# A change to a kernel

A Trainium2 kernel in raw Bass. Each change is traced through the code before it is run; then its result is given, and at the end why.

## The inputs

The reference program's inputs, by name, type and shape:

~~~text
x: float32 [8, 256, 512]
ctx_2048: float32 [8, 256, 512]
L0_xattn_Wq: float32 [256, 256]
L0_xattn_bq: float32 [256]
L0_xattn_Wk: float32 [256, 256]
L0_xattn_bk: float32 [256]
L0_xattn_Wv: float32 [256, 256]
L0_xattn_bv: float32 [256]
L0_xattn_Wo: float32 [256, 256]
L0_xattn_bo: float32 [256]
L0_ffn_rms_weight: float32 [512]
L0_ffn_router_w: float32 [512, 8]
L0_ffn_w_gate: float32 [8, 512, 256]
L0_ffn_w_up: float32 [8, 512, 256]
L0_ffn_w_down: float32 [8, 256, 512]
L0_ffn_sw_gate: float32 [512, 256]
L0_ffn_sw_up: float32 [512, 256]
L0_ffn_sw_down: float32 [256, 512]
~~~

## The kernel

This version passes the check below. Parts that the changes do not touch are left out, as marked.

~~~python
from contextlib import ExitStack
import concourse.bass as bass
from concourse import mybir
ALU = mybir.AluOpType
ACT = mybir.ActivationFunctionType
BF16 = mybir.dt.bfloat16
F32 = mybir.dt.float32
I32 = mybir.dt.int32
AX_X = mybir.AxisListType.X
P = 128
B, C, T = 8, 256, 512
HEADS, KCH = 16, 16
SCALE = float(KCH) ** -0.5
HALVES = 2 * B
HH = 8
CT = C // P
TT = T // P
GH = 4
UNITS = HH * TT
STEPS = UNITS // GH
LEAD = 16
MAXBUF = 4
PARTS = 3
Q_PART = (0, 0, 0, 1, 1, 2)
K_PART = (0, 1, 2, 0, 1, 0)
SROWS = KCH * len(Q_PART)
NBUF = 4
LN_EPS, RMS_EPS = 1e-5, 1e-6
E, F, D = 8, 256, T
FT, DT = F // P, D // P
NTILE = B * C // P
TOPK = 2
BLOCKS = NTILE * TOPK + E - 1
GT = 4
def xattn_ffn_kernel(nc, x, ctxt, wq, bq, wk, bk, wv, bv, wo, bo, rms_w, router_w, w_gate, w_up, w_down,
# ... lines 36 to 38 left out
    parts_dram = nc.dram_tensor("parts_dram", [NBUF, 2, PARTS, P, T], BF16, kind="Internal").ap()
    den_dram = nc.dram_tensor("den_dram", [HH, T], F32, kind="Internal").ap()
    rec_dram = nc.dram_tensor("rec_dram", [HH, T], F32, kind="Internal").ap()
    num_dram = nc.dram_tensor("num_dram", [HH // GH, GH, KCH, T], F32, kind="Internal").ap()
    blocks_in = nc.dram_tensor("blocks_in", [BLOCKS, P, D], F32, kind="Internal").ap()
    blocks_out = nc.dram_tensor("blocks_out", [BLOCKS, P, D], F32, kind="Internal").ap()
# ... lines 45 to 47 left out
    rows_dram = nc.dram_tensor("rows_dram", [NBUF, PARTS, HH * TT, P], BF16, kind="Internal").ap()
    with ExitStack() as outer:
        def sem(name):
            return outer.enter_context(nc.semaphore(name))
        def sb(name, shape, dt=F32, stack=outer):
            return stack.enter_context(nc.sbuf_tensor(name, shape, dt))
# ... lines 54 to 56 left out
        stats = sb("stats", [P, B * CT, 6])
        mv = sb("mv", [P, B * CT, 2])
        rstd = sb("rstd", [P, B * CT])
        rs_a = sb("rs_a", [P, B * CT])
        rs_b = sb("rs_b", [P, B * CT])
        rstd2 = sb("rstd2", [P, B * CT])
        pv_raw = sb("pv_raw", [P, 2, HH // GH, T])
        attn = sb("attn", [P, 2, CT, T])
# ... lines 65 to 74 left out
        def asb(name, shape, dt=F32):
            return sb(name, shape, dt, attn_ctx)
        def aps(name, shape, dt=F32):
            return attn_ctx.enter_context(nc.psum_tensor(name, shape, dt))
# ... lines 79 to 108 left out
        bo_ready = sem("bo_ready")
        var_ready = sem("var_ready")
        std_ready = sem("std_ready")
        rstd_ready = sem("rstd_ready")
# ... lines 113 to 139 left out
        den_loaded = sem("den_loaded")
        den_inverted = sem("den_inverted")
        rec_written = sem("rec_written")
        rec_loaded = sem("rec_loaded")
        num_written = sem("num_written")
        num_loaded = sem("num_loaded")
        attn_ready = sem("attn_ready")
        y_ready = sem("y_ready")
        stats_ready = sem("stats_ready")
        x1_ready = sem("x1_ready")
        OUT_UNITS = (22, 23, 26, 28)
        LOOP_SLOTS = 4
        LOOPS = 3
        sp_wait_reg = [nc.sync.alloc_register(f"sp_wait{i}") for i in range(2)]
        def sync_wait(sp, *waits):
            for (_, value), reg in zip(waits, sp_wait_reg):
                if not isinstance(value, int):
                    sp.reg_mov(reg, value)
            for (sem, value), reg in zip(waits, sp_wait_reg):
                if isinstance(value, int):
                    sp.wait_ge(sem, value)
                else:
                    sp.wait_ge(zeros_ready, 1)
                    sp.wait_ge(sem, reg)
        def slots(eng, slot, tail, own=None):
            slot(0, 0, False)
            with eng.Fori(0, LOOPS) as it:
                for s0 in range(1, 1 + LOOP_SLOTS):
                    if own is None:
                        slot(s0, it, True)
                        continue
                    eng.reg_mov(own[s0 % 2], it)
                    slot(s0, eng.snap(own[s0 % 2], min_val=0, max_val=LOOPS - 1), True)
            for s in range(1 + LOOP_SLOTS * LOOPS, HALVES):
                slot(s, 0, False)
            tail(HALVES, 0, False)
        def at(per_slot, first, it):
            return first + per_slot * LOOP_SLOTS * it
        X1_START = CT + 1
        ATTN_START = 1
        LAST = CT * (B - 1)
        count = {"step": 0}
        def score_bank(s0, u):
            if s0 < HALVES - 1:
                return st_ps[:, u % 2, :], 2
            banks = MAXBUF + 2
            bank = st_ps[:, u % banks, :] if u % banks < 2 else smax_ps[:, u % banks - 2, :]
            return bank, 2 if u < 2 else banks if u >= banks else 0
        def denominators(sp, n0, it):
            sync_wait(sp, (pv_copied, at(2, 2 * n0 + 2, it)))
            sp.dma_start(den_dram.rearrange("(g j) t -> j g t", j=GH), pv_raw[KCH:P:32, n0 % 2, :, :]).then_inc(den_written, 16)
            for j in range(GH):
                sp.dma_start(num_dram[:, j].rearrange("g k t -> k g t"),
                             pv_raw[32 * j:32 * j + KCH, n0 % 2, :, :]).then_inc(num_written, 16)
            sync_wait(sp, (den_written, at(16, 16 * (n0 + 1), it)))
            sp.dma_start(den[:, :], den_dram.rearrange("h (q r) -> (h q) r", r=HH * T // P)
                         ).then_inc(den_loaded, 16)
            sync_wait(sp, (num_written, at(16 * GH, 16 * GH * (n0 + 1), it)),
                      (x1_ready, at(1, X1_START + CT * (n0 // 2 - 1), it)))
            sp.dma_start(attn[:, n0 // 2 % 2, n0 % 2, :],
                         num_dram.rearrange("g j k t -> (g j k) t")).then_inc(num_loaded, 16)
            sync_wait(sp, (den_inverted, at(1, n0 + 1, it)), (attn_ready, at(1, ATTN_START + n0, it)))
            sp.dma_start(rec_dram.rearrange("h (q r) -> (h q) r", r=HH * T // P), den[:, :]
                         ).then_inc(rec_written, 16)
            sync_wait(sp, (rec_written, at(16, 16 * (n0 + 1), it)))
            sp.dma_start(recip[:, :], rec_dram.rearrange("h (o t) -> h o t", o=1).broadcast_to([HH, KCH, T])
                         ).then_inc(rec_loaded, 16)
        def project_out(pe, s0, o, kt, bank, it):
            b0 = s0 // 2 - 1
            if kt == 0 and o == 0:
                pe.wait_ge(attn_ready, at(1, ATTN_START + 2 * (b0 + 1), it))
                pe.wait_ge(nm_copied, at(1, min(s0 + 2, HALVES), it))
            if kt == 0 and (not isinstance(it, int) or b0 > 0 or o > 0):
                pe.wait_ge(x1_ready, at(1, X1_START + 2 * b0 + o, it))
            mm = nc.tensor.matmul(bank, w_o[:, kt, o * P:(o + 1) * P], attn[:, b0 % 2, kt, :],
                                  start=(kt == 0), stop=(kt == CT - 1))
            if kt == CT - 1:
                mm.then_inc(y_ready, 1)
        def chained(dve, ins):
            count["step"] += 1
            ins.then_inc(dve_step, 1)
            dve.wait_ge(dve_step, count["step"])
        def row_stats(dve, lo, hi):
            for b in range(lo // CT, hi // CT):
                dve.wait_ge(x_loaded[b], 16)
                for t in range(CT * b, CT * (b + 1)):
                    last = nc.vector.bn_stats(stats[:, t, :], x_sb[:, t, :])
            chained(dve, last)
        def row_variance(dve, lo, hi):
            for t in range(lo, hi):
                last = nc.vector.bn_aggr(mv[:, t, :], stats[:, t, :])
            chained(dve, last)
            nc.vector.tensor_scalar(rs_a[:, lo:hi], mv[:, lo:hi, 1], LN_EPS, None, ALU.add).then_inc(var_ready, 1)
        def row_rstd(dve, lo, hi, i, dst):
            dve.wait_ge(std_ready, i + 1)
            chained(dve, nc.vector.reciprocal(rs_b[:, lo:hi], rs_b[:, lo:hi]))
            chained(dve, nc.vector.tensor_tensor(rs_a[:, lo:hi], rs_a[:, lo:hi], rs_b[:, lo:hi], ALU.mult))
            chained(dve, nc.vector.tensor_tensor(rs_a[:, lo:hi], rs_a[:, lo:hi], rs_b[:, lo:hi], ALU.mult))
            chained(dve, nc.vector.tensor_scalar(rs_a[:, lo:hi], rs_a[:, lo:hi], -0.5, 1.5, ALU.mult, ALU.add))
            chained(dve, nc.vector.tensor_tensor(dst[:, lo:hi], rs_a[:, lo:hi], rs_b[:, lo:hi], ALU.mult))
        def row_scale(dve, lo, hi, i):
            row_variance(dve, lo, hi)
            row_rstd(dve, lo, hi, i, rstd)
            chained(dve, nc.vector.tensor_tensor(rs_a[:, lo:hi], mv[:, lo:hi, 1], rstd[:, lo:hi], ALU.mult))
            chained(dve, nc.vector.tensor_tensor(rs_a[:, lo:hi], rs_a[:, lo:hi], rstd[:, lo:hi], ALU.mult))
            nc.vector.tensor_scalar(rs_a[:, lo:hi], rs_a[:, lo:hi], RMS_EPS, None, ALU.add).then_inc(var_ready, 1)
            row_rstd(dve, lo, hi, i + 1, rstd2)
            chained(dve, nc.vector.tensor_tensor(rstd[:, lo:hi], rstd[:, lo:hi], rstd2[:, lo:hi], ALU.mult))
        def invert(dve, n0, it):
            dve.wait_ge(den_loaded, at(16, 16 * (n0 + 1), it))
            nc.vector.reciprocal(den[:, :], den[:, :]).then_inc(den_inverted, 1)
        def divide(dve, n0, it):
            dve.wait_ge(rec_loaded, at(16, 16 * (n0 + 1), it))
            dve.wait_ge(num_loaded, at(16, 16 * (n0 + 1), it))
            half = attn[:, n0 // 2 % 2, n0 % 2, :]
            nc.vector.tensor_tensor(half, half, recip[:, :], ALU.mult).then_inc(attn_ready, 1)
        def residual(dve, s0, o, bank, it):
            b0 = s0 // 2 - 1
            dve.wait_ge(y_ready, 2 * b0 + o + 1 + 4 * it)
            t = CT * b0 + o + 2 * CT * it
            nc.vector.scalar_tensor_tensor(out=x_sb[:, t, :], in0=bank, scalar=bo_all[:, o:o + 1],
                                           in1=x_sb[:, t, :], op0=ALU.add, op1=ALU.add).then_inc(x1_ready, 1)
        def std(act, lo, hi, i):
            act.wait_ge(var_ready, i + 1)
            nc.scalar.activation(rs_b[:, lo:hi], rs_a[:, lo:hi], ACT.Sqrt).then_inc(std_ready, 1)
        with nc.Block() as block:
            @block.sync
            def _(sp):
                sp.dma_start(x_sb[:, 0:CT, :], x_t[0]).then_inc(x_loaded[0], 16)
                for i, w in enumerate((wk, wq, wv, wo)):
                    sp.dma_start(w_raw[:, i, :, :], w.rearrange("(o p) c -> p o c", p=P)).then_inc(w_loaded, 16)
                for i, bias in enumerate((bk, bq)):
                    for o in range(CT):
                        sp.dma_start(bqk[:, i, o:o + 1],
                                     bias[P * o:P * (o + 1)].rearrange("(h k o) -> k h o", k=KCH, o=1),
                                     allow_slow_non_contiguous=True).then_inc(b_loaded, 16)
                sp.dma_start(bo_col[:, :], bo.rearrange("(o p) -> p o", p=P),
                             allow_slow_non_contiguous=True).then_inc(b_loaded, 16)
                sp.dma_start(bv_col[:, :], bv.rearrange("(o p) -> p o", p=P),
                             allow_slow_non_contiguous=True).then_inc(b_loaded, 16)
                for b in range(1, B):
                    sp.dma_start(x_sb[:, CT * b:CT * b + CT, :], x_t[b]).then_inc(x_loaded[b], 16)
                def write_parts(n0, it):
                    for i in range(2):
                        sync_wait(sp, (low_ready, at(2, 2 * n0 + i + 1, it)))
                        sp.dma_start(parts_dram[n0 % NBUF, i].rearrange("s p t -> p s t"),
                                     parts[:, i, :, :]).then_inc(parts_written[i], 16)
                def load_stacks(n0, it):
                    if not (isinstance(it, int) and n0 < NBUF):
# ... lines 289 to 298 left out
                def rows(n0, it):
                    sync_wait(sp, (nm_parts_ready, at(1, n0 + 1, it)))
                    sp.dma_start(rows_dram[n0 % NBUF].rearrange("s r t -> r s t"),
                                 nm_parts[:, :, :]).then_inc(rows_written, 16)
                    sync_wait(sp, (rows_written, at(16, 16 * (n0 + 1), it)))
                    sp.dma_start(q_stack[n0 % NBUF][SROWS:SROWS + PARTS, :, :],
                                 rows_dram[n0 % NBUF].rearrange("s (h j) t -> s h (j t)", h=HH)
                                 ).then_inc(rows_loaded[n0 % NBUF], 16)
# ... lines 307 to 317 left out
                def slot(s0, it, loop):
                    if loop or s0 > 0:
                        denominators(sp, s0 - 1, it)
                    if loop or s0 + 3 < HALVES:
                        write_parts(s0 + 3, it)
                    if loop or s0 + 1 < HALVES:
                        rows(s0 + 1, it)
                    if loop or s0 + 3 < HALVES:
                        load_stacks(s0 + 3, it)
                slots(sp, slot, lambda *a: None)
            @block.gpsimd
            def _(pool):
# ... lines 330 to 336 left out
                def ones(i):
                    nc.gpsimd.memset(k_stack[i][SROWS:SROWS + PARTS, :, :], 1.0).then_inc(ones_ready, 1)
                    pool.wait_ge(ones_ready, 2 * i + 1)
                    nc.gpsimd.memset(v_t[i][:, :, :, KCH:32], 1.0).then_inc(ones_ready, 1)
                    pool.wait_ge(ones_ready, 2 * i + 2)
                ones(0)
                ones(1)
                def split(n0, it):
                    for i in range(2):
                        pool.wait_ge(high_ready, at(2, 2 * n0 + i + 1, it))
                        nc.gpsimd.tensor_tensor(rest[:, i, :], qk32[:, i, :], parts[:, i, 0, :],
                                                ALU.subtract).then_inc(mid_rest_ready, 1)
                        pool.wait_ge(mid_ready, at(2, 2 * n0 + i + 1, it))
                        nc.gpsimd.tensor_tensor(parts[:, i, 2, :], rest[:, i, :], parts[:, i, 1, :],
                                                ALU.subtract).then_inc(low_ready, 1)
# ... lines 352 to 357 left out
                def load_c(n0, it):
                    b0 = n0 // 2
                    pool.wait_ge(v_ready, at(1, n0 - 2, it))
                    nc.gpsimd.dma_start(c_sb[:, b0 % 2, :, :], c_t[b0 + 2 * it]).then_inc(c_loaded[b0 % 2], 16)
                def clear_blocks(s0, it):
                    if s0 == 1:
                        pool.wait_ge(zeros_ready, 1)
                    for k in range(3):
                        nc.gpsimd.dma_start(blocks_in[3 * (s0 - 1) + k + 3 * LOOP_SLOTS * it], zeros[:, :]
                                     ).then_inc(zeroed, 16)
                def slot(s0, it, loop):
                    if s0 % 2 == 1 and (loop or s0 + 3 < HALVES):
                        load_c(s0 + 3, it)
                    if loop or s0 + 3 < HALVES:
                        split(s0 + 3, it)
                    if loop or 0 < s0 <= BLOCKS // 3:
                        clear_blocks(s0, it)
                slots(pool, slot, lambda *a: None)
                pool.wait_ge(zeroed, 16 * BLOCKS)
            @block.scalar
            def _(act):
                def qk_bias(n0, i, it):
                    act.wait_ge(qk_ready, at(2, 2 * n0 + i + 1, it))
                    if not (isinstance(it, int) and n0 == 0):
                        act.wait_ge(mid_rest_ready, at(2, 2 * n0 + i - 1, it))
                    nc.scalar.activation(qk32[:, i, :], proj_ps[:, :], ACT.Identity,
                                         bias=bqk[:, i, n0 % 2:n0 % 2 + 1]).then_inc(qk32_ready, 1)
                def v_copy(n0, it):
                    act.wait_ge(v_ready, at(1, n0 + 1, it))
                    if not (isinstance(it, int) and n0 < NBUF):
                        act.wait_ge(pv_done, at(STEPS, STEPS * (n0 - NBUF + 1), it))
                    nc.scalar.activation(v_t[n0 % NBUF][:, :, :, 0:KCH],
                                         proj_ps[:, :].rearrange("p (s h k) -> p s h k", s=TT, k=KCH),
                                         ACT.Copy).then_inc(vt_copied, 1)
                std(act, 0, CT, 0)
                act.wait_ge(b_loaded, 16 * 6)
                for n in range(3):
                    qk_bias(n, 0, 0)
                    qk_bias(n, 1, 0)
                    v_copy(n, 0)
                    if n == 1:
                        std(act, CT, B * CT, 1)
                def pv_copy(g0, it):
                    act.wait_ge(pv_done, at(STEPS, STEPS // 2 * (g0 + 1), it))
                    if g0 % 2 == 0 and g0 >= 2:
                        act.wait_ge(den_written, at(16, 16 * (g0 // 2), it))
                        act.wait_ge(num_written, at(16 * GH, 16 * GH * (g0 // 2), it))
                    nc.scalar.activation(pv_raw[:, g0 // 2 % 2, g0 % 2, :], pv_ps[:, :], ACT.Copy).then_inc(pv_copied, 1)
                def slot(s0, it, loop):
                    proj = loop or s0 + 3 < HALVES
                    for u in range(UNITS):
                        act.wait_ge(st_ready, at(UNITS, UNITS * s0 + u + 1, it))
                        k0 = STEPS * s0 + u // GH
                        if u % GH == 0 and (loop or k0 >= 2):
                            act.wait_ge(pv_done, at(STEPS, k0 - 1, it))
                        nc.scalar.activation(probs[:, k0 % 2, u % GH, :], score_bank(s0, u)[0],
                                             ACT.Exp, scale=SCALE).then_inc(exp_done, 1)
                        if u == 2 and (loop or s0 > 0):
                            pv_copy(2 * s0 - 1, it)
                        if u == (20 if s0 == HALVES - 1 else 18):
                            pv_copy(2 * s0, it)
                        if s0 == HALVES - 1 and u in (4, 8):
                            std(act, 0, LAST, 2 + u // 8)
                        if proj and u in (3, 9):
                            qk_bias(s0 + 3, u // 9, it)
                        if proj and u == 16:
                            v_copy(s0 + 3, it)
                slots(act, slot, lambda s0, it, loop: pv_copy(2 * s0 - 1, it))
            @block.tensor
            def _(pe):
                pe.wait_ge(zeros_ready, 1)
                for _ in range(4):
                    nc.tensor.matmul(pv_ps[:, :], zeros[:, 0:P], zeros[:, :], start=True, stop=True)
                pe.wait_ge(ident_ready, 2)
                pe.wait_ge(w_loaded, 16 * 4)
                for i in range(4):
                    for o in range(CT):
                        for kt in range(CT):
                            mm = nc.tensor.transpose(smax_ps[:, i, kt * C + o * P:kt * C + (o + 1) * P],
                                                     w_raw[:, i, o, kt * P:(kt + 1) * P], ident[:, :])
                    mm.then_inc(wt_ready, 1)
                pe.wait_ge(wt_copied, 4)
                pe.wait_ge(b_loaded, 16 * 6)
                for o in range(CT):
                    for kt in range(CT):
                        mm = nc.tensor.matmul(pv_ps[:, o:o + 1], w_o[:, kt, o * P:(o + 1) * P], bv_col[:, kt:kt + 1],
                                              start=(kt == 0), stop=(kt == CT - 1))
                mm.then_inc(bo_ready, 1)
                def project_qk(n0, i, kt, it):
                    if kt == 0 and i == 0:
                        pe.wait_ge(c_loaded[(n0 // 2) % 2], 16 * (n0 // 4 + 1) + 16 * it)
                        if n0 >= 4 and n0 % 2 == 0:
                            pe.wait_ge(x1_ready, at(1, X1_START + n0 - 4, it))
                        elif n0 >= 3:
                            pe.wait_ge(nm_copied, at(1, n0 - 2, it))
                        elif n0 >= 1:
                            pe.wait_ge(vt_copied, n0)
                    elif kt == 0:
                        pe.wait_ge(qk32_ready, at(2, 2 * n0 + 1, it))
                        pe.wait_ge(xn_ready, n0 // 2 + 1 + 2 * it)
                    src = c_sb[:, (n0 // 2) % 2, :, :] if i == 0 else xn
                    mm = nc.tensor.matmul(proj_ps[:, :], w_t[:, i, kt, (n0 % 2) * P:(n0 % 2) * P + P],
                                          src[:, kt, :], start=(kt == 0), stop=(kt == CT - 1))
                    if kt == CT - 1:
                        mm.then_inc(qk_ready, 1)
                def project_v(n0, st, it):
                    if st == 0:
                        pe.wait_ge(qk32_ready, at(2, 2 * n0 + 2, it))
                    for kt in range(CT):
                        mm = nc.tensor.matmul(proj_ps[:, st * P:(st + 1) * P],
                                              c_sb[:, (n0 // 2) % 2, kt, st * P:(st + 1) * P],
                                              w_t[:, 2, kt, (n0 % 2) * P:(n0 % 2) * P + P],
                                              start=(kt == 0), stop=(kt == CT - 1))
                    if st == TT - 1:
                        mm.then_inc(v_ready, 1)
                def max_pass(n0, u, it):
                    n0s = n0 % NBUF
                    if u == 0:
                        pe.wait_ge(stack_loaded[n0s], 16 * 2 * PARTS * (n0 // NBUF + 1) + 16 * 2 * PARTS * it)
                    i0 = UNITS * n0 + u
                    if not isinstance(it, int) or i0 >= MAXBUF:
                        pe.wait_ge(max_done, at(UNITS, i0 - MAXBUF + 1, it))
                    tt = u % TT
                    nc.tensor.matmul(smax_ps[:, u % MAXBUF, :], q_stack[n0s][0:SROWS, u // TT, tt * P:(tt + 1) * P],
                                     k_stack[n0s][0:SROWS, u // TT, :], start=True, stop=True).then_inc(s_ready, 1)
                def turn_max(n0, it):
                    pe.wait_ge(vt_copied, at(1, min(n0 + 3, HALVES), it))
                    if n0 >= HALVES - 2:
                        pe.wait_ge(x1_ready, X1_START + HALVES - 4)
                        pe.wait_ge(nm_copied, n0)
                    pe.wait_ge(max_done, at(UNITS, UNITS * (n0 + 1), it))
                    nc.tensor.transpose(proj_ps[0:UNITS, 0:P], negmax[:, n0 % 2, :], ident[:, :]).then_inc(nm_turned, 1)
# ... lines 490 to 516 left out
                def project(n0):
                    for i in range(2):
                        for kt in range(CT):
                            project_qk(n0, i, kt, 0)
                    for st in range(TT):
                        project_v(n0, st, 0)
# ... lines 523 to 555 left out
                def tail(s0, it, loop):
                    pv(STEPS * s0 - 1, it)
                slots(pe, slot, tail, [pe.alloc_register(f"round{i}") for i in range(2)])
            @block.vector
            def _(dve):
                def normalize(b0, it):
                    if not (isinstance(it, int) and b0 == 0):
                        dve.wait_ge(qk_ready, at(2, 2 * (2 * b0 - 1) + 2, it))
                    for ct in range(CT):
                        t = CT * b0 + ct + 2 * CT * it
                        last = nc.vector.tensor_scalar(xn[:, ct, :], x_sb[:, t, :], mv[:, t, 0:1], rstd[:, bass.ds(t, 1)],
                                                       ALU.subtract, ALU.mult)
                    last.then_inc(xn_ready, 1)
                def high(n0, i, it):
                    dve.wait_ge(qk32_ready, at(2, 2 * n0 + i + 1, it))
                    if not (isinstance(it, int) and n0 == 0):
                        dve.wait_ge(parts_written[i], at(16, 16 * n0, it))
                    nc.vector.tensor_copy(parts[:, i, 0, :], qk32[:, i, :]).then_inc(high_ready, 1)
                def mid(n0, i, it):
                    dve.wait_ge(mid_rest_ready, at(2, 2 * n0 + i + 1, it))
                    nc.vector.tensor_copy(parts[:, i, 1, :], rest[:, i, :]).then_inc(mid_ready, 1)
                def maxima(n0, u, it):
                    dve.wait_ge(s_ready, at(UNITS, UNITS * n0 + u + 1, it))
                    if u == 0 and (not isinstance(it, int) or n0 >= 2):
                        dve.wait_ge(nm_turned, at(1, n0 - 1, it))
                    nc.vector.tensor_reduce(negmax[:, n0 % 2, u:u + 1], smax_ps[:, u % MAXBUF, :],
                                            AX_X, ALU.max, negate=True).then_inc(max_done, 1)
# ... lines 583 to 598 left out
                row_stats(dve, 0, CT)
                row_variance(dve, 0, CT)
                row_rstd(dve, 0, CT, 0, rstd)
                normalize(0, 0)
                for i in range(4):
# ... lines 604 to 610 left out
                dve.wait_ge(bo_ready, 1)
                nc.vector.tensor_tensor(bo_all[:, :], bo_col[:, :], pv_ps[:, 0:CT], ALU.add).then_inc(x1_ready, X1_START)
                row_stats(dve, CT, 3 * CT)
                high(0, 0, 0)
# ... lines 615 to 621 left out
                row_stats(dve, 6 * CT, B * CT)
                row_variance(dve, CT, B * CT)
                high(1, 1, 0)
                mid(1, 1, 0)
                row_rstd(dve, CT, B * CT, 1, rstd)
                normalize(1, 0)
                for u in range(UNITS):
                    maxima(0, u, 0)
                    if u in (5, 13):
                        high(2, u // 13, 0)
                    if u in (8, 16):
                        mid(2, u // 16, 0)
                max_parts(0, 0)
                for u in range(LEAD):
                    maxima(1, u, 0)
                def row_stats_of(s0, o, it):
                    t = CT * (s0 // 2 - 1) + o + 2 * CT * it
                    dve.wait_ge(x1_ready, X1_START + 2 * (s0 // 2 - 1) + o + 1 + 4 * it)
                    nc.vector.bn_stats(stats[:, bass.ds(t, 1), :], x_sb[:, bass.ds(t, 1), :]).then_inc(stats_ready, 1)
                def slot(s0, it, loop):
                    outs = s0 % 2 == 0 and s0 > 0
                    proj = loop or s0 + 3 < HALVES
                    for u in range(UNITS):
                        n0 = s0 + 1 + (u + LEAD) // UNITS
                        if loop or n0 < HALVES:
                            maxima(n0, (u + LEAD) % UNITS, it)
                        if u == 1 and s0 % 2 == 1 and (loop or s0 + 3 < HALVES):
                            normalize((s0 + 3) // 2, it)
                        if proj and u in (4, 10):
                            high(s0 + 3, u // 10, it)
                        if proj and u in (7, 13):
                            mid(s0 + 3, u // 13, it)
                        if u == 8 and (loop or s0 > 0):
                            invert(dve, s0 - 1, it)
                        if u == 17 and (loop or s0 > 0):
                            divide(dve, s0 - 1, it)
                        if u == 19 and (loop or s0 + 1 < HALVES):
                            max_parts(s0 + 1, it)
                        if outs and u in (24, 29):
                            residual(dve, s0, u // 29, proj_ps[:, :], it)
                        if outs and u in (26, 31):
                            row_stats_of(s0, u // 31, it)
                        if s0 == HALVES - 1 and u == 0:
                            dve.wait_ge(stats_ready, LAST)
                            row_scale(dve, 0, LAST, 2)
                slots(dve, slot, lambda *a: None)
        attn_ctx.close()
        token_ctx = ExitStack()
        def tsb(name, shape, dt=F32):
            return sb(name, shape, dt, token_ctx)
        def tps(name, shape, dt=F32):
            return token_ctx.enter_context(nc.psum_tensor(name, shape, dt))
        w_gu = tsb("w_gu", [P, E, DT, 2 * F])
        GROUPS = NTILE // GT
        GLEN = DT * GT * P
        PER = E // GROUPS
        stretch = tsb("stretch", [P, 2 * GROUPS * GLEN])
        h_all = stretch[:, GROUPS * GLEN:].rearrange("p (t d) -> p t d", d=D)
        w_dn = stretch[:, GLEN:(GROUPS + 1) * GLEN].rearrange("p (e a d) -> p e a d", e=E, a=FT)
        def ht_of(g):
            g = (g + 1) % GROUPS
            return stretch[:, g * GLEN:(g + 1) * GLEN].rearrange("p (a s) -> p a s", a=DT)
        silu_g = attn[:, 0, :, :]
        h_in = attn[:, 1, :, :]
        sh_act = pv_raw
        act_gu = zeros[:, 0:F]
        act_t = zeros[:, F:2 * F].rearrange("p (a t) -> p a t", a=FT)
        y_sb = [rms_bc, recip]
        h_t = sh_act[:, 1, :, :].rearrange("p r (a t) -> p r a t", a=DT)
        NR = 8
        rt = tsb("rt", [P, NR, NTILE, E])
        small = tsb("small", [P, 16, NTILE])
        blk = tsb("blk", [P, 48, E])
        blk_e = tsb("blk_e", [P, 64])
        blk_i = tsb("blk_i", [P, 64], I32)
        slot_i = tsb("slot_i", [P, 2, NTILE], I32)
        iota_i = tsb("iota_i", [P, 64], I32)
        iota = tsb("iota", [P, 64])
        rank = tsb("rank", [P, E])
        chosen = tsb("chosen", [P, NTILE, E], BF16)
        before = tsb("before", [P, P], BF16)
        ones_bf = tsb("ones_bf", [P, P], BF16)
        tr_ps = tps("tr_ps", [P, 2, D])
        lg_ps = tps("lg_ps", [P, NTILE, E])
        cnt_ps = tps("cnt_ps", [P, 2, NTILE, E])
        big_ps = tps("big_ps", [P, 4, 2 * F])
# ... lines 708 to 742 left out
        GOT = (NTILE - GT) // TOPK
# ... lines 744 to 746 left out
        def pairs(eng, step, n):
            rounds = (n - 4) // 2
            for t in range(3):
                step(t, 0)
            with eng.Fori(0, rounds) as it:
                step(3, it)
                step(4, it)
            for t in range(3 + 2 * rounds, n):
                step(t, 0)
        OUT_AFTER = GT - 1
        def inner(k0, lag, it):
            return k0 >= lag or not isinstance(it, int)
        with nc.Block() as block:
# ... lines 760 to 766 left out
                def load_down(g):
                    if g < GROUPS - 1:
                        sync_wait(sp, (shgu_ready, FT * (g + 1)))
                    else:
                        sync_wait(sp, (scattered_first, 16 * TOPK * GT))
                    for e in range(PER * g, PER * (g + 1)):
                        sp.dma_start(w_dn[:, e, :, :], w_down[e].rearrange("(a p) d -> p a d", p=P)).then_inc(wdn_loaded, 16)
                def load(k0, it):
                    src = blocks_in[k0 + 2 * it]
                    if inner(k0, 2, it):
                        sync_wait(sp, (in_turned, k0 - 1 + 2 * it))
                    sp.dma_start(h_in[:, k0 % 2, :], src).then_inc(in_loaded[k0 % 2], 16)
# ... lines 779 to 792 left out
            @block.gpsimd
            def _(pool):
                nc.gpsimd.iota(iota_i[:, :], [[1, 64]], base=0, channel_multiplier=0).then_inc(const_ready, 1)
                nc.gpsimd.memset(ones_bf[:, :], 1.0).then_inc(const_ready, 1)
                pool.wait_ge(const_ready, 2)
                nc.gpsimd.affine_select(out=before[:, :], in_=ones_bf[:, :], compare_op=ALU.is_ge, fill=0.0,
                                        base=-1, pattern=[[1, P]], channel_multiplier=-1).then_inc(const_ready, 1)
                pool.wait_ge(h_ready, NTILE)
                pool.wait_ge(slots_ready, 1)
                for t in range(NTILE):
                    for c in range(TOPK):
                        nc.gpsimd.indirect_dma_start(
                            rows_in, bass.IndirectOffsetOnAxis(ap=slot_i[:, c, t:t + 1], axis=0),
                            h_all[:, t, :], None).then_inc(scattered_first if t < GT else scattered, 16)
                for i in range(2):
                    pool.wait_ge(y_stored[i], 16 * ((BLOCKS + 1 - i) // 2))
                pool.wait_ge(scattered, 16 * TOPK * (NTILE - GT))
                for t in range(NTILE):
                    if t >= GOT:
                        pool.wait_ge(mixed, t - GOT + 1)
                    for c in range(TOPK):
                        nc.gpsimd.indirect_dma_start(
                            h_all[:, GT + TOPK * (t % GOT) + c, :], None, rows_out,
                            bass.IndirectOffsetOnAxis(ap=slot_i[:, c, t:t + 1], axis=0)).then_inc(got[c][t % GOT], 16)
            @block.scalar
            def _(act):
                def turn_h(t):
                    act.wait_ge(h_turned, t + 1)
                    dst = ht_of(t // GT)[:, :, t % GT * P:(t % GT + 1) * P]
                    nc.scalar.activation(dst, tr_ps[:, t % 2, :].rearrange("p (a t) -> p a t", a=DT),
                                         ACT.Copy).then_inc(ht_ready, 1)
                def silu(j):
                    act.wait_ge(shgu_ready, j + 1)
                    if j >= 2:
                        act.wait_ge(shact_ready, j - 1)
                    nc.scalar.activation(silu_g[:, j % 2, :], big_ps[:, 2 * (j % 2), :], ACT.Silu).then_inc(shsilu_done, 1)
                for t in range(NTILE):
                    turn_h(t)
                    if t == GT - 1:
                        silu(0)
                    if t in (GT, GT + 1):
                        std(act, LAST, NTILE, 4 + t - GT)
                act.wait_ge(gap_ready, 1)
                nc.scalar.activation(small[:, 3, :], small[:, 2, :], ACT.Exp).then_inc(egap_ready, 1)
                for j in range(1, FT * (GROUPS - 1)):
                    silu(j)
                for e in range(PER * 2, PER * 3):
                    act.dma_start(w_dn[:, e, :, :], w_down[e].rearrange("(a p) d -> p a d", p=P)).then_inc(wdn_loaded, 16)
                def turn_in(k0, it):
                    act.wait_ge(in_turned, k0 + 1 + 2 * it)
                    if inner(k0, 2, it):
                        act.wait_ge(gu_ready, k0 - 1 + 2 * it)
                    nc.scalar.activation(h_t[:, k0 % 2, :, :], tr_ps[:, k0 % 2, :].rearrange("p (a t) -> p a t", a=DT),
                                         ACT.Copy).then_inc(inT_ready, 1)
                def y_copy(k0, it):
                    act.wait_ge(dn_ready, k0 + 1 + 2 * it)
                    if inner(k0, 2, it):
                        act.wait_ge(y_stored[k0 % 2], 16 * (k0 // 2) + 16 * it)
                    nc.scalar.activation(y_sb[k0 % 2][:, :], y_ps[:, k0 % 2, :], ACT.Copy).then_inc(y_copied, 1)
                    act.wait_ge(y_copied, k0 + 1 + 2 * it)
                    act.dma_start(blocks_out[k0 + 2 * it], y_sb[k0 % 2][:, :]).then_inc(y_stored[k0 % 2], 16)
                turn_in(0, 0)
                def step(k0, it):
                    act.wait_ge(gu_ready, k0 + 1 + 2 * it)
                    if k0 >= 1:
                        act.wait_ge(act_ready, k0 + 2 * it)
                    else:
                        act.wait_ge(shact_ready, FT * (GROUPS - 1))
                    nc.scalar.activation(silu_g[:, 0, 0:F], gu_ps[:, 0:F], ACT.Silu).then_inc(silu_done, 1)
                    if k0 + 1 < BLOCKS:
                        turn_in(k0 + 1, it)
                    if k0 >= 1:
                        y_copy(k0 - 1, it)
                pairs(act, step, BLOCKS)
                y_copy(BLOCKS - 1, 0)
                act.wait_ge(act_ready, BLOCKS)
                for j in range(FT * (GROUPS - 1), FT * GROUPS):
                    silu(j)
            @block.tensor
            def _(pe):
                def logits(t):
                    pe.wait_ge(ht_ready, t + 1)
                    for a in range(DT):
                        mm = nc.tensor.matmul(lg_ps[:, t, :], ht_of(t // GT)[:, a, t % GT * P:(t % GT + 1) * P], w_rt[:, a, :],
                                              start=(a == 0), stop=(a == DT - 1))
                    mm.then_inc(lg_ready, 1)
                def turn_h(t):
                    pe.wait_ge(h_ready, t + 1)
                    if t == OUT_AFTER + 1:
                        pe.wait_ge(x1_ready, X1_START + NTILE)
                    elif t >= 2:
                        pe.wait_ge(ht_ready, t - 1)
                    for a in range(DT):
                        mm = nc.tensor.transpose(tr_ps[:, t % 2, a * P:(a + 1) * P], h_all[:, t, a * P:(a + 1) * P],
                                                 ident[:, :])
                    mm.then_inc(h_turned, 1)
# ... lines 889 to 913 left out
                def out_last(o):
                    pe.wait_ge(ht_ready, OUT_AFTER + 1)
                    for kt in range(CT):
                        project_out(pe, HALVES, o, kt, tr_ps[:, o, :], 0)
# ... lines 918 to 942 left out
                def turn_in(k0, it):
                    pe.wait_ge(in_loaded[k0 % 2], 16 * (k0 // 2 + 1) + 16 * it)
                    if inner(k0, 2, it):
                        pe.wait_ge(inT_ready, k0 - 1 + 2 * it)
                    else:
                        pe.wait_ge(shared_added, 2 * GT - 1 + k0)
                    for a in range(DT):
                        mm = nc.tensor.transpose(tr_ps[:, k0 % 2, a * P:(a + 1) * P], h_in[:, k0 % 2, a * P:(a + 1) * P],
                                                 ident[:, :])
                    mm.then_inc(in_turned, 1)
                def down(k0, expert, it):
                    pe.wait_ge(actT_ready, k0 + 1 + 2 * it)
                    if inner(k0, 2, it):
                        pe.wait_ge(y_copied, k0 - 1 + 2 * it)
                    for a in range(FT):
                        mm = nc.tensor.matmul(y_ps[:, k0 % 2, :], act_t[:, a, :], w_dn[:, bass.ds(expert, 1), a, :],
                                              start=(a == 0), stop=(a == FT - 1))
                    mm.then_inc(dn_ready, 1)
                def turn_act(k0, it):
                    pe.wait_ge(act_ready, k0 + 1 + 2 * it)
                    if k0 >= 1:
                        pe.wait_ge(actT_ready, k0 + 2 * it)
                    for a in range(FT):
                        mm = nc.tensor.transpose(at_ps[:, a, :], act_gu[:, a * P:(a + 1) * P], ident[:, :])
                    mm.then_inc(act_turned, 1)
                expert_reg = [pe.alloc_register(f"expert_reg{i}") for i in range(2)]
                def load_expert(k0, it):
                    pe.reg_load(expert_reg[k0 % 2], blk_i[0:1, bass.ds(k0 + 2 * it, 1)])
                def expert_of(k0):
                    return pe.snap(expert_reg[k0 % 2], min_val=0, max_val=E - 1)
# ... lines 973 to 986 left out
                    mm.then_inc(gu_ready, 1)
                    if k0 + 1 < BLOCKS:
                        turn_in(k0 + 1, it)
                    if k0 >= 1:
                        down(k0 - 1, expert_of(k0 - 1), it)
                    if k0 + 1 < BLOCKS:
                        load_expert(k0 + 1, it)
                pairs(pe, step, BLOCKS)
                turn_act(BLOCKS - 1, 0)
                down(BLOCKS - 1, expert_of(BLOCKS - 1), 0)
                for t in range(2 * GT, 3 * GT):
                    shared_down(t)
                pe.wait_ge(act_ready, BLOCKS)
                pe.wait_ge(actT_ready, BLOCKS)
                shared_gates(6)
                pe.wait_ge(y_copied, BLOCKS)
                shared_gates(7)
                for t in range(3 * GT, NTILE):
                    shared_down(t)
            @block.vector
            def _(dve):
                V = nc.vector
                def make_h(t):
                    V.scalar_tensor_tensor(out=h_all[:, t, :], in0=x_sb[:, t, :], scalar=mv[:, t, 0:1], in1=rms_bc[:, :],
                                           op0=ALU.subtract, op1=ALU.mult).then_inc(h_part, 1)
                    dve.wait_ge(h_part, t + 1)
                    V.tensor_scalar(h_all[:, t, :], h_all[:, t, :], rstd[:, t:t + 1], None, ALU.mult).then_inc(h_ready, 1)
                def shared_act(j):
                    g, c = j // FT, j % FT
                    dve.wait_ge(shsilu_done, j + 1)
                    if g >= 2:
                        dve.wait_ge(shdn_ready, GT * (g - 1))
                    V.tensor_tensor(sh_act[:, g % 2, c, :], silu_g[:, j % 2, :], big_ps[:, 2 * (j % 2) + 1, :],
                                    ALU.mult).then_inc(shact_ready, 1)
                def shared_add(t):
                    dve.wait_ge(shdn_ready, t + 1)
                    V.tensor_tensor(x_sb[:, t, :], x_sb[:, t, :], tr_ps[:, t % 2, :], ALU.add).then_inc(shared_added, 1)
                dve.wait_ge(shared_loaded, 16 * 5)
                for t in range(8):
                    make_h(t)
                invert(dve, HALVES - 1, 0)
                for t in range(8, LAST):
                    make_h(t)
                divide(dve, HALVES - 1, 0)
                dve.wait_ge(num_written, 16 * GH * HALVES)
                shared_act(0)
                dve.wait_ge(const_ready, 3)
                chained(dve, V.tensor_copy(iota[:, :], iota_i[:, :]))
                chained(dve, V.tensor_scalar(rank[:, :], iota[:, 0:E], -1.0, float(E), ALU.mult, ALU.add))
                for o in range(CT):
                    residual(dve, HALVES, o, tr_ps[:, o, :], 0)
                    dve.wait_ge(x1_ready, X1_START + LAST + o + 1)
                    chained(dve, V.bn_stats(stats[:, LAST + o, :], x_sb[:, LAST + o, :]))
                row_scale(dve, LAST, NTILE, 4)
                for t in range(LAST, NTILE):
                    make_h(t)
                def by_expert(ap):
                    return ap.rearrange("p (t o) -> p t o", o=1).broadcast_to([P, NTILE, E])
                def by_tile(ap):
                    return ap.rearrange("p (o e) -> p o e", o=1).broadcast_to([P, NTILE, E])
                def pick(dst, logit, top):
                    chained(dve, V.tensor_reduce(top, logit, AX_X, ALU.max))
                    chained(dve, V.tensor_tensor(dst, logit, by_expert(top), ALU.is_equal))
                    chained(dve, V.tensor_tensor(dst, dst, by_tile(rank[:, :]), ALU.mult))
                    chained(dve, V.tensor_reduce(small[:, 4, :], dst, AX_X, ALU.max))
                    chained(dve, V.tensor_tensor(dst, dst, by_expert(small[:, 4, :]), ALU.is_equal))
                LG, M1, M2, LG2, TOT, PA, PB, POS = (rt[:, i, :, :] for i in range(8))
                dve.wait_ge(lg_ready, NTILE)
                chained(dve, V.tensor_copy(LG, lg_ps[:, :, :]))
                pick(M1, LG, small[:, 0, :])
                chained(dve, V.scalar_tensor_tensor(out=LG2, in0=M1, scalar=-3.0e38, in1=LG, op0=ALU.mult, op1=ALU.add))
                pick(M2, LG2, small[:, 1, :])
                V.tensor_tensor(chosen[:, :, :], M1, M2, ALU.add).then_inc(chosen_ready, 1)
                V.tensor_tensor(small[:, 2, :], small[:, 1, :], small[:, 0, :], ALU.subtract).then_inc(gap_ready, 1)
                dve.wait_ge(cnt_ready, 1)
                chained(dve, V.tensor_copy(TOT, cnt_ps[:, 1, :, :]))
                src, dst = TOT, PA
                for s in (1, 2, 4, 8):
                    V.tensor_copy(dst[:, 0:s, :], src[:, 0:s, :])
                    chained(dve, V.tensor_tensor(dst[:, s:NTILE, :], src[:, s:NTILE, :], src[:, 0:NTILE - s, :], ALU.add))
                    src, dst = dst, (PB if dst is PA else PA)
                run = src
                total = run[:, NTILE - 1, :]
                chained(dve, V.tensor_scalar(blk_e[:, 0:NTILE], iota[:, 0:NTILE], float(P), None, ALU.mult))
                chained(dve, V.tensor_tensor(blk[:, 0:NTILE, :],
                                             total.rearrange("p (o e) -> p o e", o=1).broadcast_to([P, NTILE, E]),
                                             blk_e[:, 0:NTILE].rearrange("p (t o) -> p t o", o=1).broadcast_to([P, NTILE, E]),
                                             ALU.is_gt))
                nb, na, spare = blk[:, 45, :], blk[:, 46, :], blk[:, 47, :]
                chained(dve, V.tensor_reduce(nb, blk[:, 0:NTILE, :].rearrange("p t e -> p e t"), AX_X, ALU.add))
                src, dst = nb, na
                for s in (1, 2, 4):
                    V.tensor_copy(dst[:, 0:s], src[:, 0:s])
                    chained(dve, V.tensor_tensor(dst[:, s:E], src[:, s:E], src[:, 0:E - s], ALU.add))
                    src, dst = dst, (spare if dst is na else na)
                ends, first = src, dst
                chained(dve, V.tensor_tensor(first, ends, nb, ALU.subtract))
                chained(dve, V.tensor_scalar(first, first, float(P), None, ALU.mult))
                chained(dve, V.tensor_tensor(POS, run, TOT, ALU.subtract))
                chained(dve, V.tensor_tensor(POS, POS, by_tile(first), ALU.add))
                chained(dve, V.tensor_tensor(POS, POS, cnt_ps[:, 0, :, :], ALU.add))
                for c, m in enumerate((M1, M2)):
                    chained(dve, V.tensor_tensor(LG, m, POS, ALU.mult))
                    chained(dve, V.tensor_reduce(small[:, 8 + c, :], LG, AX_X, ALU.add))
                V.tensor_copy(slot_i[:, :, :], small[:, 8:10, :]).then_inc(slots_ready, 1)
                shared_act(1)
                shared_act(2)
                dve.wait_ge(egap_ready, 1)
                chained(dve, V.tensor_scalar(small[:, 4, :], small[:, 3, :], 1.0, None, ALU.add))
                chained(dve, V.reciprocal(small[:, 6, :], small[:, 4, :]))
                chained(dve, V.tensor_tensor(small[:, 7, :], small[:, 3, :], small[:, 6, :], ALU.mult))
                chained(dve, V.tensor_tensor(blk[:, 0:BLOCKS, 0:E - 1],
                                             iota[:, 0:BLOCKS].rearrange("p (t o) -> p t o", o=1).broadcast_to([P, BLOCKS, E - 1]),
                                             ends[:, 0:E - 1].rearrange("p (o e) -> p o e", o=1).broadcast_to([P, BLOCKS, E - 1]),
                                             ALU.is_ge))
                chained(dve, V.tensor_reduce(blk_e[:, 0:BLOCKS], blk[:, 0:BLOCKS, 0:E - 1], AX_X, ALU.add))
                V.tensor_copy(blk_i[:, 0:BLOCKS], blk_e[:, 0:BLOCKS]).then_inc(blocks_ready, 1)
                shared_act(3)
# ... lines 1105 to 1108 left out
                def turn_copy(k0, it):
                    dve.wait_ge(act_turned, k0 + 1 + 2 * it)
                    if k0 >= 1:
                        dve.wait_ge(dn_ready, k0 + 2 * it)
                    V.tensor_copy(act_t[:, :, :], at_ps[:, :, :]).then_inc(actT_ready, 1)
                def step(k0, it):
                    if k0 >= 1:
                        turn_copy(k0 - 1, it)
                    dve.wait_ge(silu_done, k0 + 1 + 2 * it)
                    if k0 >= 1:
                        dve.wait_ge(act_turned, k0 + 2 * it)
                    V.tensor_tensor(act_gu[:, :], silu_g[:, 0, 0:F], gu_ps[:, F:2 * F], ALU.mult).then_inc(act_ready, 1)
                pairs(dve, step, BLOCKS)
                turn_copy(BLOCKS - 1, 0)
                def mix(t):
                    dve.wait_ge(shared_added, t + 1)
                    for c in range(TOPK):
                        dve.wait_ge(got[c][t % GOT], 16 * (t // GOT + 1))
                        done = V.scalar_tensor_tensor(out=x_sb[:, t, :], in0=h_all[:, GT + TOPK * (t % GOT) + c, :],
                                                      scalar=small[:, 6 + c, t:t + 1], in1=x_sb[:, t, :],
                                                      op0=ALU.mult, op1=ALU.add)
                        if c == 0:
                            chained(dve, done)
                        else:
                            done.then_inc(mixed, 1)
# ... lines 1134 to 1147 left out
_INS = [n for n in (
# ... lines 1149 to 1151 left out
def kernel(**inputs):
# ... lines 1153 to 1157 left out
    for name in _INS:
        a = np.ascontiguousarray(inputs[name])
        arrays[f"in_{name}"] = a
        args.append(nc.dram_tensor(f"in_{name}", a.shape, mybir.dt.from_np(a.dtype), kind="ExternalInput").ap())
    args.append(nc.dram_tensor("out_0", (B, C, T), F32, kind="ExternalOutput").ap())
# ... lines 1163 to 1166 left out
~~~

## The check

Each version is built for the chip and then run in the instruction-level simulator with its race detector on. The run must end, and the outputs must be finite and agree with the reference within bounds. A version can fail by a data race, a semaphore race, a deadlock, NaN or inf, wrong values, a read of memory that it has not written, or a refusal by the build. The simulator fills memory that was never written with NaN and refuses most reads of bytes that still belong to an earlier tile.

## Change 1, to the kernel above

~~~diff
--- before.py
+++ after.py
@@ -178,6 +178,7 @@
         X1_START = CT + 1
         ATTN_START = 1
         LAST = CT * (B - 1)
+        EARLY = LAST - CT
         count = {"step": 0}
         def score_bank(s0, u):
             if s0 < HALVES - 1:
@@ -416,8 +417,8 @@
                             pv_copy(2 * s0 - 1, it)
                         if u == (20 if s0 == HALVES - 1 else 18):
                             pv_copy(2 * s0, it)
-                        if s0 == HALVES - 1 and u in (4, 8):
-                            std(act, 0, LAST, 2 + u // 8)
+                        if s0 == HALVES - 2 and u in (4, 8):
+                            std(act, 0, EARLY, 2 + u // 8)
                         if proj and u in (3, 9):
                             qk_bias(s0 + 3, u // 9, it)
                         if proj and u == 16:
@@ -661,9 +662,9 @@
                             residual(dve, s0, u // 29, proj_ps[:, :], it)
                         if outs and u in (26, 31):
                             row_stats_of(s0, u // 31, it)
-                        if s0 == HALVES - 1 and u == 0:
-                            dve.wait_ge(stats_ready, LAST)
-                            row_scale(dve, 0, LAST, 2)
+                        if s0 == HALVES - 2 and u == 0:
+                            dve.wait_ge(stats_ready, EARLY)
+                            row_scale(dve, 0, EARLY, 2)
                 slots(dve, slot, lambda *a: None)
         attn_ctx.close()
         token_ctx = ExitStack()
@@ -831,7 +832,7 @@
                     if t == GT - 1:
                         silu(0)
                     if t in (GT, GT + 1):
-                        std(act, LAST, NTILE, 4 + t - GT)
+                        std(act, EARLY, NTILE, 4 + t - GT)
                 act.wait_ge(gap_ready, 1)
                 nc.scalar.activation(small[:, 3, :], small[:, 2, :], ACT.Exp).then_inc(egap_ready, 1)
                 for j in range(1, FT * (GROUPS - 1)):
@@ -1025,7 +1026,7 @@
                 for t in range(8):
                     make_h(t)
                 invert(dve, HALVES - 1, 0)
-                for t in range(8, LAST):
+                for t in range(8, EARLY):
                     make_h(t)
                 divide(dve, HALVES - 1, 0)
                 dve.wait_ge(num_written, 16 * GH * HALVES)
@@ -1037,8 +1038,9 @@
                     residual(dve, HALVES, o, tr_ps[:, o, :], 0)
                     dve.wait_ge(x1_ready, X1_START + LAST + o + 1)
                     chained(dve, V.bn_stats(stats[:, LAST + o, :], x_sb[:, LAST + o, :]))
-                row_scale(dve, LAST, NTILE, 4)
-                for t in range(LAST, NTILE):
+                dve.wait_ge(stats_ready, LAST)
+                row_scale(dve, EARLY, NTILE, 4)
+                for t in range(EARLY, NTILE):
                     make_h(t)
                 def by_expert(ap):
                     return ap.rearrange("p (t o) -> p t o", o=1).broadcast_to([P, NTILE, E])
~~~

### Trace

1. Hunks in order.
- Constants: `EARLY = LAST - CT`. LAST = 2·7 = 14, so EARLY = 12.
- ScalarE `slot`: the two `std` calls at u 4 and 8 move from s0 = 15 to s0 = 14 and cover columns 0..11. They touch rs_a, rs_b, var_ready, std_ready.
- VectorE `slot`: `row_scale` moves from s0 = 15 to s0 = 14, end of u = 0, columns 0..11. It touches stats, mv, rstd, rstd2, rs_a, rs_b, dve_step, and waits stats_ready for 12.
- Second block, ScalarE: `std` covers columns 12..15.
- Second block, VectorE: `make_h` runs for 8..11 before `divide`.
- Second block, VectorE: a wait for stats_ready 14 is added, `row_scale` covers 12..15, and `make_h` runs 12..15.

2. The constant and the slot numbering. `slots` runs s0 = 0, then a loop of 3 rounds over s0 = 1..4 (slots 1..12), then 13, 14, 15 unrolled with it = 0. So `s0 == HALVES - 2` is met only in the unrolled slot 14. No loop register reaches the new calls, and each is issued once.

3. Are the statistics for rows 0..11 there at slot 14, u = 0? `residual` and `row_stats_of` run at even s0: s0 = 2 gives t = 0, 1 and s0 = 12 gives t = 10, 11. In the loop, t = CT*(s0//2-1)+o+4*it, so the third round's s0 = 4 (slot 12) gives 2+o+8 = 10, 11. Each increments stats_ready once, for 12 in all. `dve.wait_ge(stats_ready, EARLY)` closes this as a wait on completion. Rows 12 and 13 come later in slot 14 at u 26 and 31, in other columns of stats.

4. Does the earlier `row_scale` overwrite a mean or rstd still wanted? `normalize` runs at odd s0 with s0+3 < 16. Its last call is slot 11, normalize(7), which reads t = 14 and 15. Columns 0..11 were last read by normalize(5) in slot 7. The xn_ready increment behind each normalize is consumed by PE's `pe.wait_ge(xn_ready, n0 // 2 + 1 + 2 * it)` in the chain that leads to slot 14, so those readers are long finished.

5. Semaphore counts for the handshake. `row_variance` has incremented var_ready for columns 0..1 and 2..15, so it stands at 2, and std_ready stands at 2. In slot 14 `row_scale(dve, 0, EARLY, 2)` raises var_ready to 3, waits std_ready 3, later raises var_ready to 4 and waits std_ready 4. ScalarE calls are i = 2+4//8 = 2 and i = 2+8//8 = 3, with waits for 3 and 4. The numbers agree. What matters next is where the two queues stand.

6. Can ScalarE reach its u = 8 call while VectorE is held at u = 0? VectorE is an in-order queue, and the Trainium skill gives it as strict FIFO. At slot 14 its line `n0 = s0 + 1 + (u + LEAD) // UNITS` gives n0 = 15 with u = 0, so it issues `maxima(15, 16)` and then enters `row_scale`. Until both `std` calls have run, it issues no `maxima(15, 17)`. In the old place, s0 = 15, n0 is at least 16, `if loop or n0 < HALVES` is false and no maxima remain. The move therefore places the stall in front of 15 remaining maxima, units 17..31 of half 15.

7. What does that hold back on PE? max_done counts one per maxima. After maxima(15, 16) it is 32·15+17 = 497. `max_pass(15, v)` has i0 = 480+v and waits `max_done` for i0-3 = 477+v. For v = 20 that is 497, which passes. For v = 21 it is 498, which only maxima(15, 17) gives. So PE can go no further than max_pass(15, 20), and everything behind max_pass(15, 21) in PE's program is held too. The skill says matmuls start and complete in program order, with only LDWEIGHTS pulled ahead.

8. What does ScalarE need from PE? For each u it waits `st_ready` for 32·14+u+1 and issues the exp before the `std` of that u. The first call, after exp 4, needs score units 0..4. The second, after exp 8, needs units 5..8 as well. It also needs pv_done: at u = 4, k0 = 8·14+1 = 113 and the wait is 112; at u = 8, k0 = 114 and the wait is 113. `pv_copy(27)` at u = 2 needs pv_done 4·28 = 112. These too come from PE.

9. Where do scores 5..8 stand in PE's order against max_pass(15, 21)? PE's `scores` and `slot` are left out, so the interleaving cannot be read. The printed constraints narrow it. VectorE pairs u with max unit u+16, and takes LEAD = 16 maxima of half 1 before slot 0. A PE stream made to match issues max_pass unit 16+u near score u. Unit 21 then belongs to u = 5. Score 8 escapes only if PE issues it at least three u ahead of that pairing.

10. Could scores run that far ahead? In slots below 15 `score_bank` returns `st_ps[:, u % 2, :], 2`, two banks, so score u waits for the exp of u-2. A prefetch of one or two units is the natural limit: with scores two ahead and before max_pass in each turn, PE stops at u = 5 with score 7 issued, and score 8 still behind unit 21. If PE's max passes run ahead of VectorE, as four smax_ps banks invite, unit 21 comes earlier and even the u = 4 call may be cut off.

11. The cycle under the matched interleaving: VectorE waits std_ready 4; ScalarE's second `std` stands behind exp 8, which waits st_ready 457; PE's score 8 stands behind max_pass(15, 21), which waits max_done 498; that is maxima(15, 17), behind `row_scale` on VectorE. No other engine increments any of these. The first handshake (std_ready 3) may succeed, since score 4 can come before unit 21; the second does not.

12. The second block, should it be reached. ScalarE's `std(act, EARLY, NTILE, 4 + t - GT)` gives i = 4, 5 after turn_h(4) and turn_h(5). Those need h tiles 0..5, made by `make_h` before the later `row_scale`. var_ready goes to 5 and 6, which agrees. Columns 12..15 match on both engines.

13. Statistics and h there: `dve.wait_ge(stats_ready, LAST)` covers rows 12, 13, and rows 14, 15 are `chained`. The make_h ranges 0..7, 8..11, 12..15 leave no gap, so `h_part` at t+1 stays in step. rstd for 0..11 was written by `row_scale` in slot 14, whose last product is chained. The new bounds are sound.

14. Weighing. Ranges, counts, and overwrite hazards close. The fault is the placement: a two-trip handshake with ScalarE now sits on VectorE while PE still depends on maxima. It would be met in slot 14 on every schedule with the matched interleaving. The unseen PE slot leaves a limited chance that scores run at least three units ahead. The forecast is a deadlock among VectorE, ScalarE and PE.

Verdict before the run: it deadlocks (chance of passing: 17 in 100).

### Result

The version deadlocked.

~~~text
DeadlockException: Deadlock detected!
simulate(): machine quiescent with 48 timeline(s) still parked — deadlock:
  core 0 I-1682: parked on SemWait { wait: SyncWait { sync_type: semaphore, id: 148, ant_name: Some("st_ready"), wait_mode: sem_ge_imm, wait_value: Some(455), wait_reg: None }, receive_overhead_ns: 8 }
  core 0 I-3863: parked on SemWait { wait: SyncWait { sync_type: semaphore, id: 138, ant_name: Some("max_done"), wait_mode: sem_ge_imm, wait_value: Some(498), wait_reg: None }, receive_overhead_ns: 29 }
~~~

## Trying a fix

Step 11 found this cycle. The message's `max_done` 498 is PE at max_pass(15, 21); `st_ready` 455 is ScalarE at slot 14's u = 6, before its second `std`. The repair must place both sides after the maxima, `divide` and `max_parts(15)`, but before PE needs slot 14's residual.

~~~diff
--- before.py
+++ after.py
@@ -418,6 +418,6 @@
                         if u == (20 if s0 == HALVES - 1 else 18):
                             pv_copy(2 * s0, it)
-                        if s0 == HALVES - 2 and u in (4, 8):
-                            std(act, 0, EARLY, 2 + u // 8)
+                        if s0 == HALVES - 2 and u in (20, 22):
+                            std(act, 0, EARLY, 2 + u // 22)
                         if proj and u in (3, 9):
                             qk_bias(s0 + 3, u // 9, it)
@@ -663,5 +663,5 @@
                         if outs and u in (26, 31):
                             row_stats_of(s0, u // 31, it)
-                        if s0 == HALVES - 2 and u == 0:
+                        if s0 == HALVES - 2 and u == 19:
                             dve.wait_ge(stats_ready, EARLY)
                             row_scale(dve, 0, EARLY, 2)
~~~

VectorE enters `row_scale` after maxima(15, 31), `divide` and `max_parts(15)`, so PE is owed nothing before the residual at u = 24. ScalarE needs scores through 22, likely ahead of the output matmul at unit 26 that needs that residual. The indices stay 2 and 3. The risk is a left-out PE wait, or a turn of the maxima placed later than supposed; both look small. Chance of passing: 88 in 100.

The patched version passed the check.

The run confirms that with `row_scale` at u = 19 and `std` at u = 20 and 22 the ring is gone; the patched version was not run on a chip. The patch cures the fault, keeps the work in slot 14 and gives up its early start there. "must place both sides after" is too strong: the ring is also broken if both `std` calls stand before the exps whose scores lie behind `max_pass(15, 21)`, since the maxima then resume after a finite stall. The PE order at unit 26 was a guess at left-out lines.

## Why change 1 failed

The deciding rule is that in-order queues which wait on semaphores in a ring never move. It comes from the code and from the queue rules of the Trainium skill. In the passing kernel the same `row_scale` sat in slot 15, where `n0 < HALVES` is false, so no maxima remained to hold back. A chip would hang too (not run).

The trace in hindsight. The forecast was right. Steps 6 and 7 decided it and hold: the stall stands before `maxima(15, 17)`, and PE stops at `max_pass(15, 21)`. Steps 9 to 11 rested on the left-out PE `slot` and `scores`. Step 10's conditional "with score 7 issued" did not happen: only scores 0..5 had arrived. Hence step 11's "exp 8, which waits st_ready 457" was never reached; ScalarE stopped two exps earlier. The result settles the open doubt of step 14: scores do not run three units ahead. It also confirms the first handshake of step 11 as far as ScalarE's part goes, since exp 4 and the first `std` precede exp 6 in its queue. The patched version leaves the ranges and counts of steps 3, 5, 12 and 13 as they were, and it passed.

To carry over. When a round trip between two in-order engines is added or moved, list what the waiting engine still owes any engine after that point, and check that the replying engine's instructions up to the reply do not need it, directly or through another queue.
